# A change to a kernel

A Trainium2 kernel in raw Bass. Each change is traced through the code before it is run; then its result is given, and at the end why.

## The inputs

The reference program's inputs, by name, type and shape:

~~~text
x: float32 [8, 100, 256]
ctx_512: float32 [8, 361, 128]
L0_attn_Wk: float32 [256, 256]
L0_attn_bk: float32 [256]
L0_attn_Wv: float32 [256, 1024]
L0_attn_bv: float32 [1024]
L0_attn_Wf: float32 [1024, 256]
L0_attn_bf: float32 [256]
L0_xattn_Wq: float32 [256, 256]
L0_xattn_bq: float32 [256]
L0_xattn_Wk: float32 [128, 256]
L0_xattn_bk: float32 [256]
L0_xattn_Wv: float32 [128, 256]
L0_xattn_bv: float32 [256]
L0_ffn_W_shared: float32 [256, 256]
L0_ffn_b_shared: float32 [256]
L0_ffn_W_experts: float32 [8, 256, 256]
L0_ffn_b_experts: float32 [8, 256]
L0_ffn_W_router: float32 [8, 256]
L0_ffn_b_router: float32 [8]
L1_attn_w_qkv: float32 [768, 256]
L1_attn_w_proj: float32 [256, 256]
L1_attn_b_proj: float32 [256]
L1_xattn_Wq: float32 [256, 256]
L1_xattn_bq: float32 [256]
L1_xattn_Wk: float32 [128, 256]
L1_xattn_bk: float32 [256]
L1_xattn_Wv: float32 [128, 256]
L1_xattn_bv: float32 [256]
L1_xattn_Wo: float32 [256, 256]
L1_xattn_bo: float32 [256]
L1_ffn_centroids: float32 [8, 256]
L1_ffn_routing_bias: float32 [8]
L1_ffn_Wfc_r: float32 [8, 1024, 256]
L1_ffn_Wproj_r: float32 [8, 256, 1024]
L1_ffn_Wfc_sh: float32 [2, 1024, 256]
L1_ffn_Wproj_sh: float32 [2, 256, 1024]
L2_attn_w_qkv: float32 [256, 768]
L2_attn_b_qkv: float32 [768]
L2_attn_w_proj: float32 [256, 256]
L2_attn_b_proj: float32 [256]
L2_xattn_Wq: float32 [256, 1024]
L2_xattn_Wk: float32 [128, 1024]
L2_xattn_Wv: float32 [128, 1024]
L2_xattn_Wo: float32 [1024, 256]
L2_xattn_bo: float32 [256]
L2_ffn_w1_w: float32 [1024, 256]
L2_ffn_w1_s: float32 [1024]
L2_ffn_w2_w: float32 [1024, 256]
L2_ffn_w2_s: float32 [1024]
L2_ffn_h1_w: float32 [1024, 1024]
L2_ffn_h1_s: float32 [1024]
L2_ffn_h2_w: float32 [1024, 1024]
L2_ffn_h2_s: float32 [1024]
L2_ffn_w3_w: float32 [256, 1024]
L2_ffn_w3_s: float32 [256]
L3_attn_Wq: float32 [256, 256]
L3_attn_Wk: float32 [256, 64]
L3_attn_Wv: float32 [256, 64]
L3_attn_Wo: float32 [256, 256]
L3_xattn_Wq: float32 [256, 256]
L3_xattn_Wkv: float32 [512, 128]
L3_xattn_Wo: float32 [256, 256]
L3_ffn_gru_w_ih: float32 [3072, 256]
L3_ffn_gru_w_hh: float32 [3072, 1024]
L3_ffn_expr_w: float32 [1024, 256]
L3_ffn_ctx_w: float32 [1024, 256]
L3_ffn_ctx_b: float32 [1024]
L3_ffn_gate_w: float32 [8, 512, 256]
L3_ffn_up_w: float32 [8, 512, 256]
L3_ffn_down_w: float32 [8, 256, 512]
L3_ffn_shared_gate_w: float32 [512, 256]
L3_ffn_shared_up_w: float32 [512, 256]
L3_ffn_shared_down_w: float32 [256, 512]
~~~

## The kernel

This version passes the check below. Parts that the changes do not touch are left out, as marked.

~~~python
from contextlib import ExitStack, contextmanager
import numpy as np
import concourse.bass as bass
from concourse import mybir
F32 = mybir.dt.float32
I32 = mybir.dt.int32
BF16 = mybir.dt.bfloat16
ACT = mybir.ActivationFunctionType
ALU = mybir.AluOpType
AX = mybir.AxisListType.X
B, S, D, E = 8, 100, 256, 8
T = B * S
P = 128
C = D // P
NK, KR, KC = 361, 121, 3
# ... lines 16 to 66 left out
AT_PIECES = 0
# ... lines 68 to 76 left out
KINDS = dict(A=("first", "whole", "mixture", "turned", "cross"), B=("causal", "wide"), C=("band", "cross"))
ROUNDS = dict(causal=1, wide=8, first=1, whole=1, mixture=0, turned=1, cross=4, band=1)
TILES_OF = dict(causal=2, wide=8, first=2, whole=1, mixture=0, turned=1, cross=8, band=2)
MASKED_TILES = dict(causal=2, wide=0, first=2, whole=0, mixture=0, turned=0, cross=0, band=2)
SCALED = dict(causal=0, wide=8, first=0, whole=0, mixture=0, turned=1, cross=0, band=0)
PEAKS = dict(causal=0, wide=8, first=0, whole=1, mixture=0, turned=1, cross=0, band=0)
# ... lines 83 to 90 left out
        self.before, self.now = dict(d_evac=2, a_evac=2), {}
        self.lap, self.per, self.parity = None, {}, {"d": 0, "a": 0}
    def add(self, key, n=1):
# ... lines 94 to 120 left out
def build(nc, dram, out):
    with ExitStack() as ctx:
# ... lines 123 to 142 left out
        banks = ctx.enter_context(nc.psum_tensor("banks", [P, 8, 512], F32))
        turned = scratch("turned", (B, D * S))
# ... lines 145 to 197 left out
        earlier = arena[0:S, at_sort:at_sort + S]
# ... lines 199 to 212 left out
        whh = arena[:, AT_PIECES:AT_PIECES + 36864].bitcast(BF16).rearrange("p (u j c s n) -> p u j c s n", u=8, j=4, c=2, s=3)
# ... lines 214 to 224 left out
        hs_tops = state.bitcast(BF16).rearrange("p (i u r t) -> p i u r t", i=2, u=8, t=2)[:, :, :, :, 1]
# ... lines 226 to 233 left out
        gates_T = gru(2 * 384).rearrange("p (c m r) -> p c m r", c=2, m=12)
        pair_sum = gru(2 * 96).rearrange("p (c m b) -> p c m b", c=2, m=12)
        rest_sum = gru(2 * 64).rearrange("p (c m b) -> p c m b", c=2, m=8)
        pre = gru(2 * 64).rearrange("p (c m b) -> p c m b", c=2, m=8)
# ... lines 238 to 289 left out
        sorted_x = sorted_flat.rearrange("p (i w) -> p i w", i=ROW_RING)
        sorted_ids = sorted_flat.bitcast(I32).rearrange("p (i w) -> p i w", i=ROW_RING)[:, :, D:D + 1]
        assert 19200 + ROW_RING * (D + 1) <= 21400
        h3 = arena[:, 10240:13440].rearrange("p (f t) -> p f t", f=4)
        silu3 = arena[:, 13440:14240].rearrange("p (r t) -> p r t", r=2)
        at = 0
        def room(n, start=None):
            nonlocal at
            if start is not None:
                at = start
            a = arena[:, at:at + n]
            at += n
            return a
        def common(start):
            a = {}
            a["qA"] = room(4 * T, start).rearrange("p (c t) -> p c t", c=4)
            a["pT"] = room(H * KC * S)
            a["oT"] = room(8 * S)
            a["tops"] = room(4 * P)[0:S].rearrange("p (c n) -> p c n", c=4)
            a["sT"] = room(416)
            a["rec"] = room(13)
            a["R"] = room(416)
            return a
        mem = dict(A=common(WA_USED))
        here = mem["A"]
        here["ctx"] = room(B * NKP).rearrange("p (b k) -> p b k", b=B)
        here["vX"] = room(2 * KC * 512).rearrange("p (u c n) -> p u c n", u=2, c=KC)
        shared_at = at
        here["kS"] = room(4 * T).rearrange("p (c t) -> p c t", c=4)
        here["vA"] = room(2 * 1024).rearrange("p (u n) -> p u n", u=2)
        shared_end = at
        here["kX"] = room(3 * 4 * NK, shared_at).rearrange("p (u c k) -> p u c k", u=3, c=4)
        assert at <= shared_end
        ybv = room(D, shared_end)
        yq = room(4)
        yk = room(4)
        k1 = room(2 * C * NK).rearrange("p (u c k) -> p u c k", u=2, c=C)
        v1 = room(2 * KC * D).rearrange("p (u c n) -> p u c n", u=2, c=KC)
        P1 = here["pT"][0:S, 4000:4000 + 2 * NKP].rearrange("p (u k) -> p u k", u=2)
        gates4 = room(2 * P)[0:S].rearrange("p (g b e) -> p g b e", g=2, b=4)
        gT = room(2 * S).rearrange("p (g s) -> p g s", g=2)
        f_b4 = room(D)
        bf_row = room(D)[0:1]
        bo_row = room(D)[0:1]
        xbv = room(D)
        rtb = room(E)
        abv = room(8)
        ak = room(4)
        assert at <= ARENA, at
        mem["B"] = here = {}
        here["ctx"] = room(B * NKP, WB_USED).rearrange("p (b k) -> p b k", b=B)
        vbv = room(D)
        xbo_row = room(D)[0:1]
        cbq = room(4)
        cbk = room(4)
        here["tops"] = room(4 * P)[0:S].rearrange("p (c n) -> p c n", c=4)
        here["vC"] = room(2 * 512).rearrange("p (u n) -> p u n", u=2)
        here["sT"] = room(416)
        here["rec"] = room(13)
        here["R"] = room(416)
        here["oT"] = room(4 * S)
        oTw = room(8 * S)
        here["pT"] = room(H * S)
        pTw = room(2 * 2 * KC * S).rearrange("p (u i n) -> p u i n", u=2, i=2)
        Pw = room(4 * 2 * NKP)[0:S].rearrange("p (u i k) -> p u i k", u=4, i=2)
        kW = room(4 * NK).rearrange("p (u k) -> p u k", u=4)
        vW = room(2 * KC * 1024).rearrange("p (u c n) -> p u c n", u=2, c=KC)
        qk = room(2 * 8 * 4 * S).rearrange("p (g c t) -> p g c t", g=2, c=8)
        assert at <= AT_WORK2, at
        mem["C"] = common(WB_N + WC_N)
        here = mem["C"]
        here["kS"] = room(T)
        turn = room(2 * 8 * S).rearrange("p (u n) -> p u n", u=2)
        vS = room(B * P).rearrange("p (b n) -> p b n", b=B)
        wo_by_kv = room(4 * D, 36000).rearrange("p (c n) -> p c n", c=4)
        assert at <= ARENA, at
        here["kX"] = room(3 * 4 * NK, 0).rearrange("p (u c k) -> p u c k", u=3, c=4)
        here["vX"] = room(2 * KC * 512).rearrange("p (u c n) -> p u c n", u=2, c=KC)
        here["ctx"] = room(B * NKP).rearrange("p (b k) -> p b k", b=B)
        assert 7168 <= at - B * NKP and at <= AT_WC, at
# ... lines 370 to 376 stand in the diff
            "picked", "placed", "tiles_known", "zero_set", "xt_full", "xt_evac", "y_ready",
            "l_zero", "l_sorted", "l_held", "l_up0", "l_up1", "l_up2", "l_down0", "l_down1", "l_down2", "l_shared",
            "l_px0", "l_px1", "l_px2", "l_py0", "l_py1", "l_back0", "l_back1", "l_back2", "l_back3",
            "l_const", "l_scales", "l_x", "l_xb", "l_wv", "l_wf", "l_wa", "l_wb", "l_wc", "l_rb", "l_w2", "l_s0", "l_s1",
            "l_s2", "l_s3", "l_w3", "l_gru0", "l_gru1", "l_cw", "l_h0", "l_h1", "l_gu", "l_dn", "l_ew", "l_seen", "l_expr", "e_out0", "e_out1", "multiplied", "summed", "squared", "split", "l_split0", "l_split1", "l_split2", "split_out0", "split_out1",
            "o_turn", "l_out")
        sem = {name: ctx.enter_context(nc.semaphore(name)) for name in names}
        block = ctx.enter_context(nc.Block())
        RING = {"d": 4, "a": 6}
        MARK = {}
        UNIT = {}
        def load_of(stage, t):
            return 16 * (stage * sum(k % 3 == t % 3 for k in range(PAIR_TILES + 1)) + t // 3 + 1)
        def rows_of(stage, t, ring):
            return 16 * (stage * sum(k % ring == t % ring for k in range(PAIR_TILES)) + t // ring + 1)
        def kind_of(ph, i):
            return KINDS[ph][i // B] if 0 <= i < B * len(KINDS[ph]) else None
        def before(table, ph, i, own=0):
            n = own
            for p, kinds in KINDS.items():
                if p == ph:
                    return n + sum(table[kinds[m // B]] for m in range(i))
                n += B * sum(table[k] for k in kinds)
        def norms_before(ph, s, g):
            return 2 * sum(len(kinds) + 1 for p, kinds in KINDS.items() if p < ph) + 2 * s + g
        def next_at(ph):
            return items_of(ph) - 3, 1
        def items_of(ph):
            return B * len(KINDS[ph])
        def columns_of(b, n=1):
            return slice(b * S, (b + n) * S)
        def is_soon(ph, s):
            return s > 0 and out_lag(KINDS[ph][s - 1]) == 2
        def group_slot(ph, s, g):
            return B * s + 4 * g - 3 + (1 if is_soon(ph, s) else 0)
        def out_lag(kind):
            return 0 if kind == "mixture" else 2 if kind in ("turned", "first") else 1
        def unit_of(key):
            e, k = UNIT[key]
            return banks[:, 6 + e, :], "m_full%d" % e, "m_evac%d" % e, k
        def stored(i):
            return 16 * (i // 2 + 1)
        def drain_units(i, r):
            return {(15, r): range(3 * r, 3 * r + 3), (16, 0): range(12, 15), (16, 1): range(15, 18), (16, 2): range(18, 21), (16, 3): range(21, 24)
                    }.get((i, r), ())
        def gate_of(m):
            return 1 - m // 12, m % 12 // 4, m % 4
        def staged_at(m):
            c, g, k = gate_of(m)
            return staged[c][:, 4 * g + k]
        early_h = block_of(WB_USED, 8, HALF)
        def early_units(i, r):
            return {(38, 1): (0,), (38, 3): (1,), (39, 0): (2,), (39, 1): (3,), (39, 2): (4,), (39, 3): (5,), (40, 0): (6, 7)}.get((i, r), ())
        def key_chunk(c):
            return slice(120 * c, 120 * c + KR)
        EXACT = ((0, 121), (121, 241), (241, 361))
        def strip(j):
            return slice(32 * j, 32 * j + 32)
        def wa(name, *k):
            return cut(WA, AT_WA, name, *k)
        def wb(name, *k):
            return cut(WB, AT_WB, name, *k)
        def wc(name, *k):
            return cut(WC, AT_WC, name, *k)
        def like(dst, src):
            return src if len(dst.shape) == 2 else src.rearrange("p (a b) -> p a b", a=dst.shape[1])
        @block.tensor
        def _(pe):
            n = Count(pe, sem)
            def open_unit(ring):
                n.wait(ring + "_evac", n.got(ring + "_evac") - 1)
                bank = RING[ring] + n.parity[ring]
                n.parity[ring] ^= 1
                return banks[:, bank, :], n.add(ring + "_evac")
            def evacuated(ring, unit=None):
                n.wait(ring + "_evac", n.got(ring + "_evac") if unit is None else unit)
            def full(ring, last):
                last.then_inc(sem[ring + "_full"], 1)
                n.add(ring + "_full")
            def turn_rows(ring, src, chunks):
# ... lines 457 to 510 left out
            def group_work(ph, i, r):
                part = slice(r * P, (r + 1) * P)
                for s, kind in enumerate(KINDS[ph]):
                    for g in range(2):
# ... lines 515 to 518 left out
                        if kind == "band":
# ... lines 520 to 530 left out
                            if at_ == 1:
                                project_group(ph, ("q", r, 0), wc("wq", C)[:, :, part], s, g)
                                project_group(ph, ("q", r, 1), wc("wqs", C)[:, :, part], s, g)
                        if kind in ("first", "causal"):
# ... lines 535 to 538 left out
                            if at_ == 1:
                                project_group(ph, ("q", r), wq[:, :, part], s, g)
                        if kind == "wide" and at_ >= 0 and (at_, r) >= (0, 2) and (at_, r) < (2, 0):
                            lo, hi = ((0, 2), (2, 4), (4, 5), (5, 6), (6, 7), (7, 8))[4 * at_ + r - 2]
                            for c in range(lo, hi):
# ... lines 544 to 546 left out
                        if kind == "turned" and at_ == 1:
                            project_group(ph, ("q", r) if r < 2 else ("k", r - 2), wa("s_wqkv", C)[:, :, part], s, g)
# ... lines 549 to 670 left out
            def key_rows(ph, i, t):
# ... lines 672 to 676 left out
                if kind == "whole":
                    wait("sc_free", before(ROUNDS, ph, i + 1))
                    for c, (lo, hi) in enumerate(EXACT):
                        last = nc.tensor.transpose(banks[0:hi - lo, 4, columns_of(c)], P1[:, i % 2, lo:hi], ident[0:S, 0:S])
                elif kind == "turned":
# ... lines 682 to 726 left out
            def weighted_values(ph, i):
# ... lines 728 to 730 left out
                if kind == "turned":
# ... lines 732 to 735 left out
                elif kind == "whole":
                    need(ph, "vX", i, 1)
                    u, full_ = open_m(ph, "pv", i)
                    for c, (lo, hi) in enumerate(EXACT):
                        last = nc.tensor.matmul(u[0:S, 0:D], pT[0:hi - lo, columns_of(c)], v1[0:hi - lo, i % 2, c, :],
# ... lines 741 to 765 left out
            def out_product(ph, i):
# ... lines 767 to 776 left out
                elif kind == "turned":
# ... lines 778 to 814 left out
            def wide_step(ph, i, r, e):
# ... lines 816 to 832 left out
                if 0 <= p < 8 * B:
# ... lines 834 to 838 left out
                    for jj in range(2):
                        for c, (lo, hi) in enumerate(EXACT):
                            last = nc.tensor.transpose(banks[0:hi - lo, 4 + jj, columns_of(c)], Pw[:, p % 4, jj, lo:hi], ident[0:S, 0:S])
# ... lines 842 to 848 left out
                if 0 <= p - 1 < 8 * B:
# ... lines 850 to 856 left out
                    for c, (lo, hi) in enumerate(EXACT):
                        for jj in range(2):
                            head = 2 * u + jj
                            last = nc.tensor.matmul(wide_out[0][64 * jj:64 * jj + 64, columns_of(u % 4)],
                                                    vW[0:hi - lo, j % 2, c, 64 * head:64 * head + 64],
                                                    pTw[0:hi - lo, (p - 1) % 2, jj, columns_of(c)], start=c == 0, stop=c == KC - 1,
# ... lines 863 to 867 left out
            def stream(ph):
                for i in range(-3, items_of(ph) + 2):
# ... lines 870 to 881 left out
                    for r in range(4):
# ... lines 883 to 898 left out
                        if now in ("whole", "turned") and r == 1:
# ... lines 900 to 921 left out
                        if kind_of(ph, i - 2) == "turned" and r == 1:
# ... lines 923 to 929 left out
                        if kind_of(ph, i - 2) == "turned" and r == 2:
# ... lines 931 to 934 left out
                        if then in ("turned", "causal") and r == 2:
# ... lines 936 to 1036 left out
            evacuated("a")
            for b in range(1, B):
                shared_row(b)
            MARK["shared1_down"] = n.value("d_full", n.got("d_evac"))
            turn_pairs(0, 0)
            ups = []
            RING["a"] = 2
            for t in range(PAIR_TILES + 1):
                if t + 1 < PAIR_TILES:
                    turn_pairs(0, t + 1)
                if t < PAIR_TILES:
                    ups.append(pairs_up(t))
                if t >= 1:
                    pairs_down(t - 1, ups[t - 1])
            RING["a"] = 6
            pe.wait_ge(sem["l_up%d" % shared_slot], load_of(0, PAIR_TILES))
            features(up_w[shared_slot], range(16))
            evacuated("a")
            pe.wait_ge(sem["l_down%d" % shared_slot], load_of(0, PAIR_TILES))
            down(h0T, down_w[shared_slot], 8)
            pe.wait_ge(sem["l_wb"], 16 * 4)
            pe.wait_ge(sem["l_ctxs"], 32)
            stream("B")
            pe.wait_ge(sem["l_w2"], 32)
            for q, (f, half) in enumerate(TWO_HALVES):
                if q == 2:
                    turn_rest("B")
                all_features("a", [(w1[:, kk, f * P:(f + 1) * P], XNT[:, kk, :]) for kk in range(C)], half)
                all_features("d", [(w2[:, kk, f * P:(f + 1) * P], XNT[:, kk, :]) for kk in range(C)], half)
            evacuated("d")
            MARK["slots"] = []
            for i in range(16):
                source = h0T if i < 8 else h1T
                if i == 8:
                    evacuated("a")
                pe.wait_ge(sem["l_s%d" % (i % 4)], 16 * (i // 4 + 1))
                for half in range(2):
                    k = all_features("a", [(slots[i % 4][:, kk, :], source[:, kk, :]) for kk in range(8)], half)
                MARK["slots"].append(n.value("a_evac", k))
            evacuated("a")
            pe.wait_ge(sem["l_w3"], 32)
            down(h0T, w3, 8)
            pe.wait_ge(sem["l_wc"], 16)
            pe.wait_ge(sem["l_ctxs"], 48)
            pe.wait_ge(sem["l_wo"], 16 * 24)
            stream("C")
            turn_rest("C")
            def input_gates(units):
                for v, m in enumerate(units):
                    c, g, k = gate_of(m)
                    ring = "ad"[v % 2]
                    u, _ = open_unit(ring)
                    for kk in range(C):
                        last = nc.tensor.matmul(u[:, 0:4 * S], wih[c][:, kk, g, k, :], XNT[:, kk, columns_of(4, 4)],
                                                start=kk == 0, stop=kk == C - 1)
                    full(ring, last)
            def expressions(i):
                rows = min(P, T - i * P)
                for q, ring in enumerate("ad"):
                    u, _ = open_unit(ring)
                    for kk in range(C):
                        last = nc.tensor.matmul(u[0:rows, :], XNT[:, kk, i * P:i * P + rows], ew[:, kk, 512 * q:512 * q + 512],
                                                start=kk == 0, stop=kk == C - 1)
                    full(ring, last)
            MARK["xw"] = {key: n.value(key, n.got(key)) for key in ("d_evac", "a_evac")}
            input_gates(range(12))
            pe.wait_ge(sem["l_cw"], 32)
            pe.wait_ge(sem["zeroed"], 1)
            u, k = open_unit("d")
            for j in range(4):
                for kk in range(C):
                    nc.tensor.matmul(u[32 * j:32 * j + 32, 0:256], mean[:, kk, :], cw[:, kk, 256 * j:256 * j + 256],
                                     start=kk == 0, stop=False, skip_group_check=True)
                last = nc.tensor.matmul(u[32 * j:32 * j + 32, 0:256], ones8, cb[0:1, 256 * j:256 * j + 256],
                                        start=False, stop=True, skip_group_check=True)
            full("d", last)
            MARK["h0"] = n.value("d_evac", n.got("d_evac"))
            pe.wait_ge(sem["l_ew"], 16)
            for i in range(TILES):
                expressions(i)
# ... lines 1117 to 1127 stand in the diff
                pe.wait_ge(sem["picked"], lap + 1)
                chosen_l = work_l[:, 11, 0, :]
                nc.tensor.matmul(banks[0:ROWS, bank, 0:E], earlier_l, chosen_l, start=True, stop=True, skip_group_check=True)
                nc.tensor.matmul(banks[0:ROWS, bank, E:2 * E], ones[0:ROWS, 0:ROWS], chosen_l, start=True, stop=True, skip_group_check=True
                                 ).then_inc(sem["ranked"], 1)
# ... lines 1133 to 1142 stand in the diff
                for i in range(2):
                    step_of(i, 4 * t + 2 * i)
            for lap in range(1, LAPS):
                with pe.Fori(0, LAP // 2 - 1) as t:
                    for i in range(2):
                        step_of(i, 4 * t + (2 * LAP * lap + 2 * i))
                for i in range(2):
                    step_of(i, 2 * LAP * lap + 2 * (LAP - 2) + 2 * i)
                    if i == 0:
                        rank_lap(lap, 4)
            def penalty_sum():
                pe.wait_ge(sem["pen_in"], 1)
                nc.tensor.matmul(banks[0:S, 3, 0:1], ones[0:ROWS, 0:S], pen[0:ROWS, 8:9], start=True, stop=True).then_inc(sem["pen_full"], 1)
            def gated_up(t):
                pairs_ready(1, t)
                for u_, ring in enumerate("ad"):
                    u, k = open_unit(ring)
                    for f in range(4):
                        for kk in range(C):
                            last = nc.tensor.matmul(u[:, f * P:f * P + P], gate_up_w[t % 3][:, u_, kk, f * P:f * P + P], pair_xT[:, t % 2, kk, :],
                                                    start=kk == 0, stop=kk == C - 1, skip_group_check=True)
                    full(ring, last)
                MARK["up1"].append(n.value("d_full", k))
                return k
            def gated_down(t, k):
                evacuated("d", k)
                pe.wait_ge(sem["l_down%d" % (t % 3)], load_of(1, t))
                u, k = open_unit("d")
                for f in range(4):
                    last = nc.tensor.matmul(u[:, 0:D], pair_h[:, t % 2, f, :], small_down_w[t % 3][:, f, :], start=f == 0, stop=f == 3)
                full("d", last)
                MARK["down1"].append(n.value("d_full", k))
            def gated_features(i):
                for u_ in range(2):
                    f = i // 2
                    all_features("a", [(shared_gu[:, u_, kk, f * P:(f + 1) * P], XNT[:, kk, :]) for kk in range(C)], i % 2)
            pe.wait_ge(sem["l_gu"], 16)
            for i in range(7):
                gated_features(i)
            rank_lap(LAPS, 2)
            gated_features(7)
            def held_rows(batches):
                for b in batches:
                    tokens("d", [(h3[:, f, columns_of(b)], held_down[:, f, :]) for f in range(4)], D)
            pe.wait_ge(sem["l_held"], 16)
            pe.wait_ge(sem["prod_done"], 7)
            held_rows(range(4))
            pe.wait_ge(sem["prod_done"], 8)
            held_rows(range(4, 5))
            evacuated("a")
            turn_pairs(1, 0)
            ups = []
            for t in range(PAIR_TILES + 1):
                if t + 1 < PAIR_TILES:
                    turn_pairs(1, t + 1)
                if t < PAIR_TILES:
                    ups.append(gated_up(t))
                if t == 11:
                    penalty_sum()
                if t >= 1:
                    gated_down(t - 1, ups[t - 1])
            held_rows(range(5, B))
        @block.scalar
        def _(act):
            n = Count(act, sem)
            def take():
                n.next("a_full")
                bank = RING["a"] + n.parity["a"]
                n.parity["a"] ^= 1
                n.add("a_evac")
                return banks[:, bank, :]
            def evac(dst, rows, cols, func=ACT.Copy, scale=1.0):
                nc.scalar.activation(dst, like(dst, take()[0:rows, 0:cols]), func, scale=scale).then_inc(sem["a_evac"], 1)
            def taken(*key):
                u, full_, evac_, value = unit_of(key)
                act.wait_ge(sem[full_], value)
                return u, evac_
            def evacuate(dst, rows, cols, *key, func=ACT.Copy, bias=0.0, scale=1.0):
                u, evac_ = taken(*key)
                nc.scalar.activation(dst, u[0:rows, 0:cols], func, bias=bias, scale=scale).then_inc(sem[evac_], 1)
            def group_work(ph, i, r):
                qA = mem[ph].get("qA")
                for s, kind in enumerate(KINDS[ph]):
                    for g in range(2):
# ... lines 1227 to 1242 left out
                        if kind == "wide" and at_ >= 0 and (at_, r) >= (0, 2) and (at_, r) < (2, 0):
                            lo, hi = ((0, 2), (2, 4), (4, 5), (5, 6), (6, 7), (7, 8))[4 * at_ + r - 2]
                            for c in range(lo, hi):
# ... lines 1246 to 1254 left out
                        if kind == "turned" and at_ == 1:
# ... lines 1256 to 1286 left out
            def values_of(ph, i, half):
                lo, hi, rows = ((0, 2, 120), (2, 3, KR))[half]
                u, evac_ = taken(ph, "vX", i, half)
                dst = mem[ph]["vX"][0:rows, i % 2, lo:hi, :].rearrange("p c (h e) -> p c h e", h=H)[:, :, :, 0:HD]
                nc.scalar.activation(dst, u[0:rows, 0:(hi - lo) * D].rearrange("p (c h e) -> p c h e", h=H, e=HD), ACT.Copy
# ... lines 1292 to 1340 left out
            def stream(ph):
                nc.scalar.preload_act_table(ACT.Exp)
                for i in range(-3, items_of(ph) + 2):
# ... lines 1344 to 1351 left out
                    for r in range(4):
                        if now in ("first", "band", "causal") and r < 2:
                            exponentials(ph, i, r)
                        if then in ("whole", "turned") and r == 0:
                            row_exponentials(ph, i + 1)
                        if now in ("whole", "turned") and r == 1:
# ... lines 1358 to 1378 left out
                        if past == "turned" and r == 0:
# ... lines 1380 to 1383 left out
                        if kind_of(ph, i - 2) == "turned" and r == 1:
# ... lines 1385 to 1398 left out
                        if then in ("first", "turned") and r == 2:
# ... lines 1400 to 1452 left out
            act.wait_ge(sem["xw0"], 16)
# ... lines 1454 to 1459 left out
            act.wait_ge(sem["xw1"], 16)
# ... lines 1461 to 1463 left out
            def half_of(i, c, at_):
                k = 2 * i + c + 1
                act.wait_ge(sem["pre"], at_(4, k))
                nc.scalar.activation(rz[:, c], pre[:, c], ACT.Sigmoid).then_inc(sem["rz_done"], 1)
                nc.scalar.activation(omz[:, c], pre[:, c, 4:8], ACT.Sigmoid, scale=-1.0)
                act.wait_ge(sem["n_in"], at_(4, k))
                nc.scalar.activation(cand[:, c], t1[:, c], ACT.Tanh).then_inc(sem["n_done"], 1)
# ... lines 1471 to 1526 left out
        def _(dve):
            n = Count(dve, sem)
            steps = [0]
            def step(ins):
                steps[0] += 1
                ins.then_inc(sem["v_step"], 1)
                dve.wait_ge(sem["v_step"], steps[0])
# ... lines 1534 to 1541 left out
                dve.sem_clear(sem["v_step"])
# ... lines 1543 to 1546 left out
                    dve.sem_clear(sem["v_step"])
                    steps[0] = 0
            def take():
                n.next("d_full")
                bank = RING["d"] + n.parity["d"]
                n.parity["d"] ^= 1
                n.add("d_evac")
                return banks[:, bank, :]
# ... lines 1555 to 1627 left out
            def rotated(dst, key, scale, shift):
                rotations[0] += 1
                turn_c, turn_s = turn[:, rotations[0] % 2, 0:4 * S], turn[:, rotations[0] % 2, 4 * S:]
                for part, (name, t) in enumerate((("cos", turn_c), ("sin", turn_s))):
                    u, _ = taken(*key, part)
                    table = cst(name).unsqueeze(1).to_broadcast([P, 4, S])
                    emptied_now(nc.vector.scalar_tensor_tensor(kernel_rows(t, 4), kernel_rows(u, 4), scale, table, ALU.mult, ALU.mult),
                                *key, part)
# ... lines 1636 to 1697 left out
            def divided(ph, i):
# ... lines 1699 to 1705 left out
                elif kind != "turned":
# ... lines 1707 to 1780 left out
            def stream(ph):
                for i in range(-3, items_of(ph) + 2):
# ... lines 1783 to 1788 left out
                    for r in range(4):
# ... lines 1790 to 1809 left out
                        if then == "turned" and r == 1:
# ... lines 1811 to 1831 left out
                        if kind_of(ph, i - 2) == "turned" and r == 2:
# ... lines 1833 to 1923 left out
            def pair_tiles(stage, between=lambda t: None):
                def turned(t):
                    dve.wait_ge(sem["xt_full"], stage * PAIR_TILES + t + 1)
                    nc.vector.tensor_copy(pair_xT[:, t % 2].rearrange("p k t -> p (k t)"), banks[:, t % 2, 0:D]).then_inc(sem["xt_evac"], 1)
                turned(0)
                for t in range(PAIR_TILES + 1):
                    if t + 1 < PAIR_TILES:
                        turned(t + 1)
# ... lines 1932 to 1984 left out
                if q == 2:
                    n.add("a_evac", 4)
                n.next("a_evac")
                emptied(nc.vector.scalar_tensor_tensor(h0T[:, f, half * HALF:(half + 1) * HALF], take()[:, 0:HALF],
                                                       s2[:, 1, f:f + 1], silu2[:, q % 2, :], ALU.mult, ALU.mult))
            n.add("a_evac", 32)
            def split_weights(v):
                x, y = split_in[v % 3], split_out[v % 2].rearrange("p (c s g n) -> p s c g n", c=2, s=3, g=3)
                tops = x.bitcast(BF16).rearrange("p (g c n t) -> p c g n t", g=3, c=2, t=2)[:, :, :, :, 1]
                whole = x.rearrange("p (g c n) -> p c g n", g=3, c=2)
                dve.wait_ge(sem["l_split%d" % (v % 3)], 64 * (v // 3 + 1))
                if v >= 2:
                    dve.wait_ge(sem["split_out%d" % (v % 2)], 16 * (v // 2))
                for c in range(2):
                    nc.vector.tensor_copy(y[:, 0, c], tops[:, c])
                for c in range(2):
                    last = nc.vector.tensor_tensor(whole[:, c], whole[:, c], tops[:, c], ALU.subtract)
                step(last)
                for c in range(2):
                    nc.vector.tensor_copy(y[:, 1, c], tops[:, c])
                for c in range(2):
                    last = nc.vector.tensor_tensor(y[:, 2, c], whole[:, c], tops[:, c], ALU.subtract)
                last.then_inc(sem["split"], 1)
            for v in range(32):
                split_weights(v)
            dve.wait_ge(sem["l_w3"], 32)
            for b in range(B):
                xs = X[:, b * D:(b + 1) * D]
                emptied(nc.vector.tensor_tensor(y2[0:S, b % 2, :], take()[0:S, 0:D], w3s[0:S, :], ALU.mult))
                own()
                step(nc.vector.tensor_tensor(xs, xs, y2[0:S, b % 2, :], ALU.add))
                statistics(b)
            signal("set_open")
            stream("C")
            phase_over()
            norm_rest("C")
            n.wait("a_evac", n.got("a_evac"))
            step(nc.vector.memset(mean[:, :, :], 0.0))
            for kk in range(C):
                last = nc.vector.tensor_reduce(mean[:, kk, 0:B], XNT[:, kk, :].rearrange("p (b s) -> p b s", b=B), AX, ALU.add)
            step(last)
            nc.vector.tensor_scalar(mean[:, :, :], mean[:, :, :], 1.0 / S, None, ALU.mult).then_inc(sem["zeroed"], 1)
            def input_gates(units):
                for m in units:
                    emptied(nc.vector.tensor_copy(staged_at(m), take()[:, 0:4 * S].rearrange("p (b s) -> p b s", b=4)))
            def split_state(i, c):
                whole = lambda part: hs[:, i, 4 * c:4 * c + 4, B * part:B * part + B]
                tops = lambda part: hs_tops[:, i, 4 * c:4 * c + 4, B * part:B * part + B]
                step(nc.vector.tensor_tensor(whole(1), whole(0), tops(0), ALU.subtract))
                nc.vector.tensor_tensor(whole(2), whole(1), tops(1), ALU.subtract).then_inc(sem["h_turned"], 1)
            step(nc.vector.memset(state, 0.0))
            dve.wait_ge(sem["xw0"], 16)
            input_gates(range(1, 12, 2))
            emptied(nc.vector.transpose(hs[:, 1].rearrange("p u r -> p (u r)"), take()[:, 0:256]))
            own()
            for c in range(2):
                split_state(1, c)
            signal("h_new", 2)
            for j in range(2):
                signal("l_h%d" % j, 64)
            for i in range(TILES):
                rows = min(P, T - i * P)
                if i >= 2:
                    dve.wait_ge(sem["e_out%d" % (i % 2)], 16 * (i // 2))
                evac(expr_out[0:rows, i % 2, 512:1024], rows, 512)
            dve.wait_ge(sem["xw1"], 16)
            input_gates(range(13, 24, 2))
            n.add("a_evac", 12 + TILES)
            own()
            n.wait("a_evac", n.got("a_evac"))
            for i in range(2):
                nc.vector.tensor_copy(xin[i][:, 1, 0], staged[0][:, :, :, i]).then_inc(sem["l_x%d" % i], 16)
            settle()
            dve.sem_clear(sem["v_step"])
            steps[0] = 0
            def by_batch(a):
                return a.rearrange("p m (g b) -> p m g b", g=2)
            def step_of(i, at_):
                for c in range(2):
                    k = 2 * i + c + 1
# ... lines 2065 to 2076 stand in the diff
                    nc.vector.tensor_tensor(by_batch(t1[:, c]), by_batch(t1[:, c]), x_of(8, 12), ALU.add).then_inc(sem["n_in"], 1)
                    step(nc.vector.tensor_tensor(zh[:, c], rz[:, c, 4:8], hs[:, 1 - i, us, 0:B], ALU.mult))
                    dve.wait_ge(sem["n_done"], at_(4, k))
                    step(nc.vector.tensor_tensor(cand[:, c], cand[:, c], omz[:, c], ALU.mult))
                    step(nc.vector.tensor_tensor(hs[:, i, us, 0:B], cand[:, c], zh[:, c], ALU.add))
                    split_state(i, c)
                dve.wait_ge(sem["l_h%d" % i], at_(64, 64))
                for c in range(2):
                    last = nc.vector.transpose(h_rows[:, i, c, :].rearrange("p (b k) -> p b k", b=B),
                                               hs[:, i, 4 * c:4 * c + 4, 0:B].rearrange("p k b -> p b k"))
                last.then_inc(sem["h_new"], 2)
            def settled():
                settle()
                dve.sem_clear(sem["v_step"])
                steps[0] = 0
            def dots_of(k, chunk, at_):
                into = prod[at_]
                if k < 3:
                    x, y = ((expr, expr), (expr, seen), (seen, seen))[k]
                    last = nc.vector.tensor_tensor(into, x, y, ALU.mult)
                    if k == 1:
                        last.then_inc(sem["expr_used"], 1)
                        settle()
                    else:
                        step(last)
                    dst = dots[:, (1, 2, 0)[k], chunk, :]
                    m = E
                    last = nc.vector.tensor_reduce(dst, into[:, 0:m * ED].rearrange("p (o e d) -> p o e d", o=1, d=ED), AX, ALU.add)
                else:
                    pair_products(k - 2, at_)
                    pair_sums(k - 2, chunk, at_)
            def pair_products(s_, at_):
                m = E - s_
                step(nc.vector.tensor_tensor(prod[at_][:, 0:m * ED], seen[:, 0:m * ED], seen[:, s_ * ED:], ALU.mult))
            def pair_sums(s_, chunk, at_):
                m = E - s_
                nc.vector.tensor_reduce(gram[:, chunk, s_:s_ + (m - 1) * (E + 1) + 1:E + 1],
                                        prod[at_][:, 0:m * ED].rearrange("p (o e d) -> p o e d", o=1, d=ED), AX, ALU.add)
            def lap_tables():
                rank = cst("rank")[0:ROWS, :]
                causal = cst("causal")[0:ROWS, :]
                step(nc.vector.tensor_scalar(earlier_l, causal[:, 0:ROWS], -1.0, None, ALU.is_lt))
                later = gram.rearrange("p c q -> p (c q)")[:, 0:S]
                step(nc.vector.tensor_scalar(later, causal, -1.0, None, ALU.is_gt))
                step(nc.vector.tensor_reduce(ids_f[:, 0:1], later, AX, ALU.add))
                step(nc.vector.tensor_scalar(ids_f[:, 1:2], ids_f[:, 0:1], float(T - ROWS), None, ALU.add))
                step(nc.vector.tensor_scalar(ids_f[:, 0:1], ids_f[:, 0:1], float(-ROWS), None, ALU.add))
                step(nc.vector.tensor_scalar(base_l, rank, -float(CAP), float(E * CAP), ALU.mult, ALU.add))
                one = rank[0:1]
                nc.vector.tensor_scalar(count_l[:, 4], one, -float(CAP), float(E * CAP), ALU.mult, ALU.add)
                nc.vector.tensor_tensor(below_l, one.unsqueeze(1).to_broadcast([1, E, E]), one.unsqueeze(2).to_broadcast([1, E, E]), ALU.is_gt)
                nc.vector.tensor_scalar(steps_l, one, -float(P), float(E * P), ALU.mult, ALU.add)
                for k in range(3):
                    last = nc.vector.tensor_scalar(tile_no_l[:, k * E:k * E + E], one, -1.0, float(E * (k + 1)), ALU.mult, ALU.add)
                step(last)
            def nearer_roots():
                y, t, z = roots_l[:, 0], roots_l[:, 1], roots_l[:, 2]
                step(nc.vector.tensor_tensor(t, y, y, ALU.mult))
                step(nc.vector.tensor_tensor(t, t, z, ALU.mult))
                step(nc.vector.tensor_scalar(t, t, -0.5, 1.5, ALU.mult, ALU.add))
                step(nc.vector.tensor_tensor(y, y, t, ALU.mult))
            def first_roots(x):
                y, z = roots_l[:, 0], roots_l[:, 2]
                step(nc.vector.tensor_scalar(z, x, 1e-30, None, ALU.max))
                step(nc.vector.tensor_scalar(y.bitcast(I32), z.bitcast(I32), 1, None, ALU.arith_shift_right))
                step(nc.vector.tensor_scalar(y.bitcast(I32), y.bitcast(I32), -1.0, float(0x5F3759DF), ALU.mult, ALU.add))
                nearer_roots()
            def last_roots(x):
                nearer_roots()
                nearer_roots()
                step(nc.vector.tensor_tensor(roots_l[:, 1], x, roots_l[:, 0], ALU.mult))
            def norms_of(chunk):
                first_roots(dots[:, 0:2, chunk, :])
                last_roots(dots[:, 0:2, chunk, :])
            def inverses_of(chunk):
                w = lambda i: work_l[:, i]
                inv = r_inv[:, chunk, :]
                step(nc.vector.tensor_scalar(w(2), roots_l[:, 1, 0], 1e-12, None, ALU.max))
                step(nc.vector.reciprocal(w(3), w(2)))
                step(nc.vector.tensor_copy(inv, w(3)))
# ... lines 2157 to 2193 left out
            def lap_placed(lap, bank):
                dve.wait_ge(sem["ranked"], lap)
                step(nc.vector.tensor_tensor(place_l, banks[0:ROWS, bank, 0:E], base_l, ALU.add))
                step(nc.vector.tensor_tensor(base_l, base_l, banks[0:ROWS, bank, E:2 * E], ALU.add))
# ... lines 2198 to 2209 left out
            dve.wait_ge(sem["xw1"], 32)
# ... lines 2211 to 2335 left out
        def _(pool):
            steps = [0]
            def step(ins):
                steps[0] += 1
                ins.then_inc(sem["g_step"], 1)
                pool.wait_ge(sem["g_step"], steps[0])
            def norm_group(ph, s, g):
                for part, (lo, hi) in enumerate(((4 * g, 4 * g + 3), (4 * g + 3, 4 * g + 4))):
                    pool.wait_ge(sem["known"], 2 * norms_before(ph, s, g) + part + 1)
                    x, y, t = stats[:, lo:hi, 7], rstd[:, lo:hi], rstd[:, B + lo:B + hi]
# ... lines 2346 to 2350 left out
                    for b in range(lo, hi):
# ... lines 2352 to 2375 left out
            for lo, hi in ((ident[:, 16:17], ident[:, 48:49]), (kone[:, :], ident[:, 80:81]), (kone[:, :], ident[:, 112:113])):
                step(nc.gpsimd.tensor_tensor(kone[:, :], lo, hi, ALU.add))
# ... lines 2378 to 2447 left out
        def _(sp):
# ... lines 2449 to 2483 left out
            turned_rows = turned.rearrange("b (c p s) -> b p c s", c=C, p=P)
            turned_back = turned.rearrange("b (s d) -> b s d", s=S)
# ... lines 2486 to 2595 left out
            sp.dma_start(mem["B"]["ctx"], ctx_rows).then_inc(sem["l_ctxs"], 16)
# ... lines 2597 to 2621 left out
            whh_rows = dram["whh"].rearrange("(v q) (j c o n) -> v q j c o n", v=4, j=4, c=2, o=4)
            def load_split(v):
                ub, j_out = v // 4, v % 4
                if v >= 2:
                    sp.wait_ge(sem["split"], max(v - 2, 1))
                for j in range(4):
                    sp.dma_start(split_in[v % 3][32 * j:32 * j + 32], whh_rows[ub % 4, :, j, ub // 4, j_out, :]).then_inc(sem["l_split%d" % (v % 3)], 16)
# ... lines 2629 to 2640 left out
            def load_whh_part(ub, j):
                sp.dma_start(whh[:, ub, j].rearrange("p c s n -> p (c s n)"), whh_parts[4 * ub + j]).then_inc(sem["l_whh"], 16)
            def load_whh(blocks):
                for ub in blocks:
                    for j in range(4):
                        load_whh_part(ub, j)
# ... lines 2647 to 2693 left out
            late = [(ub, j) for ub in (1, 2, 3, 7) for j in range(4)]
            for i in range(TILES):
# ... lines 2696 to 2699 left out
                for ub, j in late[16 * i // TILES:16 * (i + 1) // TILES]:
                    if (ub, j) == (7, 0):
                        sp.wait_ge(sem["xw0"], 32)
                        sp.wait_ge(sem["xw1"], 16)
                        for k in range(2):
                            load_x(k, k, cells=((0, 0), (0, 1), (1, 1)))
                    load_whh_part(ub, j)
# ... lines 2707 to 2718 left out
            def transfers_of(row, i, at_, more=True):
                sp.wait_ge(sem["n_in"], at_(4, 2 * i + 2))
                if more:
                    load_x(row, i, 1)
                sp.wait_ge(sem["h_new"], at_(4, 2 * i + 4))
# ... lines 2724 to 2755 left out
            sp.wait_ge(sem["h_new"], 2 * S + 2)
# ... lines 2757 to 2760 left out
            sp.wait_ge(sem["h_turned"], 2 * S + 2)
# ... lines 2762 to 2803 left out
def layouts(a):
# ... lines 2805 to 2847 left out
    return dict(
# ... lines 2849 to 2856 left out
        whh=g(t("gru_w_hh")), wih=g(t("gru_w_ih")), ctx_w=rows_first(t("ctx_w").T), ctx_b=t("ctx_b")[None],
# ... lines 2858 to 2868 left out
~~~

## The check

Each version is built for the chip and then run in the instruction-level simulator with its race detector on. The run must end, and the outputs must be finite and agree with the reference within bounds. A version can fail by a data race, a semaphore race, a deadlock, NaN or inf, wrong values, a read of memory that it has not written, or a refusal by the build. The simulator fills memory that was never written with NaN and refuses most reads of bytes that still belong to an earlier tile.

## Change 1, to the kernel above

~~~diff
--- before.py
+++ after.py
@@ -370,7 +370,7 @@
         names = (
             "d_full", "d_evac", "a_full", "a_evac",
             "xn", "root_in", "root_out", "gate_d", "gate_e", "turn0", "turn1", "v_step", "a_step", "silu", "phase", "raw",
-            "gates0", "gates1", "pre", "rz_done", "n_in", "n_done", "h_new", "h_turned", "xw0", "xw1", "l_x0", "l_x1", "l_whh",
+            "gates0", "gates1", "new0", "pre", "rz_done", "n_in", "n_done", "h_new", "h_turned", "xw0", "xw1", "l_x0", "l_x1", "l_whh",
             "pen_in", "pen_full", "ranked", "seen_used", "expr_used", "scored", "zeroed", "l_xnr", "l_src", "l_fill", "l_tops", "l_pv0", "l_pv1", "l_fin0", "l_fin1", "l_fin2", "l_fin3", "l_pz0", "l_pz1", "l_pz2", "l_pz3", "l_pz4", "l_pz5", "l_pz6", "prod_done",
             "m_full0", "m_full1", "m_evac0", "m_evac1", "sc_full", "sc_free", "t_full", "t_masked", "t_free", "t_free_d", "ln", "known", "rotated", "set_open", "set_done", "y_set", "psum_set", "g_step", "peaks", "scaled", "divided", "gelu", "gates_ready", "doubled",
             "l_ctxs", "l_wo", "l_wa0", "l_small",
@@ -1117,11 +1117,11 @@
             input_gates(range(12, 24))
             evacuated("a")
             evacuated("d")
-            def gates(i, c, blocks, opens=False):
+            def gates(i, c, blocks, opens=False, lo=0, hi=384):
                 for ub in blocks:
                     for part in range(3):
                         for j in range(4):
-                            last = nc.tensor.matmul(banks[32 * j:32 * j + 32, 2 * c + i, 0:384], hs_tops[:, 1 - i, ub, :], whh[:, ub, j, c, part, :],
+                            last = nc.tensor.matmul(banks[32 * j:32 * j + 32, 2 * c + i, lo:hi], hs_tops[:, 1 - i, ub, :], whh[:, ub, j, c, part, lo:hi],
                                                     start=opens and ub == blocks[0] and part == 0, stop=ub == 7 and part == 2, skip_group_check=True)
                 return last
             def rank_lap(lap, bank):
@@ -1133,10 +1133,11 @@
             def step_of(i, turned):
                 pe.wait_ge(sem["h_turned"], turned + 1)
                 gates(i, 0, (0, 1, 2, 3), opens=True)
-                gates(i, 1, (0, 1), opens=True)
+                gates(i, 1, (0, 1, 2), opens=True)
                 pe.wait_ge(sem["h_turned"], turned + 2)
-                gates(i, 0, (4, 5, 6, 7)).then_inc(sem["gates0"], 1)
-                gates(i, 1, (2, 3))
+                gates(i, 0, (4, 5, 6, 7), lo=0, hi=256).then_inc(sem["gates0"], 1)
+                gates(i, 0, (4, 5, 6, 7), lo=256, hi=384).then_inc(sem["new0"], 1)
+                gates(i, 1, (3,))
                 gates(i, 1, (4, 5, 6, 7)).then_inc(sem["gates1"], 1)
             pe.wait_ge(sem["l_whh"], 16 * 32)
             with pe.Fori(0, LAP // 2) as t:
@@ -2065,12 +2066,18 @@
                     us = slice(4 * c, 4 * c + 4)
                     x_of = lambda lo, hi: xin[i][:, :, c, lo:hi, :].rearrange("p g m b -> p m g b")
                     dve.wait_ge(sem["gates%d" % c], at_(2, i + 1))
-                    step(nc.vector.transpose(gates_T[:, c].rearrange("p m r -> p (m r)"), banks[:, 2 * c + i, 0:384]))
-                    nc.vector.tensor_tensor(pair_sum[:, c], gates_T[:, c, :, 0:B], gates_T[:, c, :, B:2 * B], ALU.add)
+                    turned = lambda lo, hi: nc.vector.transpose(gates_T[:, c, lo:hi].rearrange("p m r -> p (m r)"), banks[:, 2 * c + i, 32 * lo:32 * hi])
+                    both = lambda lo, hi: nc.vector.tensor_tensor(pair_sum[:, c, lo:hi], gates_T[:, c, lo:hi, 0:B], gates_T[:, c, lo:hi, B:2 * B], ALU.add)
+                    step(turned(0, 12 if c else 8))
+                    both(0, 12 if c else 8)
                     if c == 0:
                         dve.wait_ge(sem["l_x%d" % i], at_(64, 64))
                     step(nc.vector.tensor_tensor(by_batch(rest_sum[:, c]), by_batch(gates_T[:, c, 0:8, 2 * B:3 * B]), x_of(0, 8), ALU.add))
                     nc.vector.tensor_tensor(pre[:, c], pair_sum[:, c, 0:8], rest_sum[:, c], ALU.add).then_inc(sem["pre"], 1)
+                    if c == 0:
+                        dve.wait_ge(sem["new0"], at_(2, i + 1))
+                        step(turned(8, 12))
+                        step(both(8, 12))
                     step(nc.vector.tensor_tensor(hn[:, c], pair_sum[:, c, 8:12], gates_T[:, c, 8:12, 2 * B:3 * B], ALU.add))
                     dve.wait_ge(sem["rz_done"], at_(4, k))
                     step(nc.vector.tensor_tensor(t1[:, c], rz[:, c, 0:4], hn[:, c], ALU.mult))
~~~

### Trace

1. The diff, hunk by hunk.
- Hunk 1: adds semaphore `new0`.
- Hunk 2: `gates` gains `lo, hi`, which slice the output `banks[32j:32j+32, 2c+i, lo:hi]` and the moving operand `whh[:, ub, j, c, part, lo:hi]`; defaults 0 and 384.
- Hunk 3: TensorE `step_of`. Block 2 of c=1 moves before the second `h_turned` wait. The c=0 blocks 4 to 7 split into columns 0:256 (increment `gates0`) and 256:384 (increment `new0`), both in bank `i`.
- Hunk 4: VectorE `step_of`. For c=0 the transpose reads bank `i` columns 0:256 after `gates0`, and columns 256:384 after `new0`; `pair_sum[:, 0]` is written as m 0:8 and 8:12. For c=1 the range stays 0:12.

2. Operands. `whh` is a bf16 view with n = 36864·2 / (8·4·2·3) = 384, so `lo:hi` of 0:256 and 256:384 lie inside it; the second starts at byte 512 of the row, element aligned. Outputs are 256 and 128 fp32 columns inside one 512-column bank. `gates_T` has m=12, r=32, so `turned(0, 8)` moves bank columns 0:256 and `turned(8, 12)` columns 256:384, in whole 32-wide blocks. Each transpose has one PSUM input on VectorE; `both` reads SBUF only. The name `turned` is assigned inside the VectorE `step_of` and shadows the outer scratch tensor only there. All operands are legal for their engines.

3. Accumulation bits in bank `2*0+i`. The opening call has `start=opens and ub == blocks[0] and part == 0`, true for ub=0, part=0, j=0..3: each clears its own quadrant and writes columns 0:384, setting those bits. Does the split reopen anything? Both new calls have `opens=False`, so no matmul starts; ub 4..7 add onto 0:256 and then onto 256:384. `stop=ub == 7 and part == 2` now fires twice per quadrant. The Trainium skill, "PSUM — Partial Sum Buffer", states that the last-matmul flag leaves the bits set. Every column still receives 8·3 = 24 terms.

4. The moved block 2 of c=1. It reads `hs_tops[:, 1-i, 2, :]` after `h_turned >= turned+1` only. `split_state(i, c)` writes `hs[:, i, 4c:4c+4]` and increments `h_turned` once, c=0 first. Before the loop `split_state(1, 0)` gives 1 and `split_state(1, 1)` gives 2. First step: turned=0, wait 1, blocks 0..3 of `hs[:, 1]` complete, block 2 among them. Step i=1: turned=2, wait 3, given by `split_state(0, 0)`. Last step (index S−1 = 99): turned=198, wait 199, the odd increment, again c=0. The read of block 2 is covered by `pe.wait_ge(sem["h_turned"], turned + 1)`. The c=1 group still sums 0,1,2 then 3 then 4..7, opening at `blocks[0]` = 0.

5. `new0` counts. TensorE increments it once per step, on the last matmul of the call, exactly as `gates0`. VectorE waits `at_(2, i + 1)` on both. `at_` is defined in lines left out; the same expression against the same one increment per step gives 1 at step 0, 2 at step 1, 100 at step 99. Can TensorE run a step ahead so another increment meets the wait? Step n+1 needs `h_turned` from `split_state(i, 0)` of step n, which VectorE issues after its `new0` wait. So the value cannot pass n+1 before that wait. Can the wait hang? The `new0` matmuls follow the `gates0` matmuls with no TensorE wait between them, so no cycle forms. Whether laps clear any of these semaphores is in lines left out; the printed TensorE `turned` values grow across laps.

6. VectorE neighbours, c=0. `both(0, 8)` reads `gates_T[:, 0, 0:8]`, written by `step(turned(0, 8))`, which waits for completion. `pre` reads `pair_sum[:, 0, 0:8]` after the `step` on `rest_sum`, which comes behind `both(0, 8)`. `step(turned(8, 12))` writes `gates_T[:, 0, 8:12]`; `step(both(8, 12))` reads it and writes `pair_sum[:, 0, 8:12]`; `hn` reads both after those two steps. Writers precede readers under each name. The previous step's readers of these slices finished through its later `step` calls. The two added `step` calls raise `v_step` and `steps[0]` together; the clear sites reset both.

7. Bank reuse across steps. TensorE rewrites bank `i` at step n+2 after `h_turned` from step n+1, which VectorE gives long after `step(turned(8, 12))` of step n completed. Bank `2+i` likewise. That order holds through `h_turned`.

8. Bank `i` within one step. Step 0, i=0, bank 0:
- TensorE: 48 matmuls (4 blocks · 3 parts · 4 quadrants) into columns 0:256; the last increments `gates0` to 1.
- TensorE, next in its queue with no wait: `gates(i, 0, (4, 5, 6, 7), lo=256, hi=384)`, 48 matmuls into bank 0, columns 256:384, partitions 32j:32j+32 for j=0..3, so all four quadrants.
- VectorE: `dve.wait_ge(sem["gates0"], ...)` passes at 1, then `turned(0, 8)` reads `banks[:, 0, 0:256]`, partitions 0 to 127.

Is the read ordered against those 48 writes? Read before writes would need a TensorE wait on something VectorE gives after the transpose; between the two calls in `step_of` there is none. Writes before read would need `new0`; VectorE waits on it only after the `pre` instruction, four instructions past the transpose. Before the change `gates0` hung on the last matmul into bank `i`, and TensorE went on to bank `2+i`; the split removes exactly that property.

Do the disjoint columns save it? The Trainium skill, "PSUM — Partial Sum Buffer", states that a TensorE write and a VectorE read on one bank and quadrant collide even at different columns, that colliding reads return wrong data, and that guards must go by bank and quadrant. A different quadrant would be safe, but the read spans all four and the writes cycle through all four. The two accesses are also released by the same event, the completion of the `gates0` matmul, so they overlap in time as well. The same happens in bank 1 at step 1, and at every step to 99.

9. The second read, `turned(8, 12)`, follows `new0`, the last write to bank `i`; TensorE is then in `gates(i, 1, (3,))` on bank `2+i`. For c=1, `turned(0, 12)` follows `gates1` on the last write to bank `2+i`, while TensorE may open step n+1 in banks `1-i` and `2+(1-i)`, both different. These reads are separated by bank.

10. Weighing. Operands, sums, semaphore counts and SBUF order close in steps 2 to 7 and 9. One fault stands: the VectorE read of bank `i` columns 0:256 is unordered with TensorE's writes to columns 256:384 of the same bank and quadrants. The lack of order holds on every schedule and is met in the first recurrence step. The remaining doubt is whether the detector judges PSUM by bank or by byte; the check names bank conflicts among data races. The forecast is a data race, a PSUM bank conflict on bank 0 at step 0.

Verdict before the run: it fails with a data race (chance of passing: 14 in 100).

### Result

The version failed with a data race.

~~~text
PsumBankConflict: PSUM bank conflict (core 0): DVE READ(banks) and the earlier PE WRITE(banks) both use PSUM bank 0, partitions 0-31, and nothing orders them: the earlier instruction is PE instruction #6624 and engine DVE is only synchronized with PE instructions through #6591.
Prior Instruction I-8381 :  PE Matmult out=[dt.float32@banks_set+256:[[4096, 32], [1, 128]]] in=[dt.bfloat16@arena_set+56320:[[90880, 128], [1, 128]], dt.bfloat16@arena_set+90753:[[90880, 128], [2, 32]]] start_tensor_calc=False stop_tensor_calc=False tile_size=(128, 32) tile_position=(0, 0) 
Current Instruction I-25772 : DVE StreamTranspose wait:S[gates0]>=1 out=[dt.float32@arena_set+43136:[[45440, 128], [1, 256]]] in=[dt.float32@banks_set:[[4096, 128], [1, 256]]]  update:S[v_step]++1
~~~

## Trying a fix

Step 8 found this. The DVE transpose released by `gates0` at 1 reads `banks` bank 0, columns 0:256, ordered only through PE #6591; PE #6624 writes column 256 onward on partitions 0-31. A repair must give the late columns another bank from their opening: bank 5, emptied by `evacuated("d")`.

~~~diff
--- before.py
+++ after.py
@@ -1122,5 +1122,5 @@
                     for part in range(3):
                         for j in range(4):
-                            last = nc.tensor.matmul(banks[32 * j:32 * j + 32, 2 * c + i, lo:hi], hs_tops[:, 1 - i, ub, :], whh[:, ub, j, c, part, lo:hi],
+                            last = nc.tensor.matmul(banks[32 * j:32 * j + 32, 5 if lo else 2 * c + i, lo:hi], hs_tops[:, 1 - i, ub, :], whh[:, ub, j, c, part, lo:hi],
                                                     start=opens and ub == blocks[0] and part == 0, stop=ub == 7 and part == 2, skip_group_check=True)
                 return last
@@ -1133,5 +1133,6 @@
             def step_of(i, turned):
                 pe.wait_ge(sem["h_turned"], turned + 1)
-                gates(i, 0, (0, 1, 2, 3), opens=True)
+                gates(i, 0, (0, 1, 2, 3), opens=True, lo=0, hi=256)
+                gates(i, 0, (0, 1, 2, 3), opens=True, lo=256, hi=384)
                 gates(i, 1, (0, 1, 2), opens=True)
                 pe.wait_ge(sem["h_turned"], turned + 2)
@@ -2067,5 +2068,5 @@
                     x_of = lambda lo, hi: xin[i][:, :, c, lo:hi, :].rearrange("p g m b -> p m g b")
                     dve.wait_ge(sem["gates%d" % c], at_(2, i + 1))
-                    turned = lambda lo, hi: nc.vector.transpose(gates_T[:, c, lo:hi].rearrange("p m r -> p (m r)"), banks[:, 2 * c + i, 32 * lo:32 * hi])
+                    turned = lambda lo, hi: nc.vector.transpose(gates_T[:, c, lo:hi].rearrange("p m r -> p (m r)"), banks[:, 5 if lo else 2 * c + i, 32 * lo:32 * hi])
                     both = lambda lo, hi: nc.vector.tensor_tensor(pair_sum[:, c, lo:hi], gates_T[:, c, lo:hi, 0:B], gates_T[:, c, lo:hi, B:2 * B], ALU.add)
                     step(turned(0, 12 if c else 8))
~~~

The first transpose now reads bank i while TensorE writes bank 5, and the second waits for `new0`. One bank serves every step: its next opening follows `h_turned`, which VectorE gives after the `step` on the second transpose. Both openings start their own bank, so each column keeps 24 terms. `rank_lap` in the loop uses bank 4. The remaining risk is a left-out user of bank 5 or a later race that the first message hid. Chance of passing: 85 in 100.

The patched version passed the check.

The run confirms that the patched version passes the check; it was not run on a chip. The patch cures the fault: `gates0` again sits on the last write to the bank that the first transpose reads. It keeps the early read and the moved block 2, gives up bank 5 during the recurrence, and adds 48 matmul calls to each step. That no left-out line uses bank 5 there was a guess. No hunk was tested alone. Another bank was not the only possible repair, as "must" above suggests: a VectorE wait on `new0` before the first transpose, which gives up the early read, or a TensorE wait between the two calls for that transpose would also order the accesses. Neither was run.

## Why change 1 failed

The rule comes from the Trainium skill, "PSUM — Partial Sum Buffer": two engines may not access one bank and quadrant unordered, even at different columns. Before the change `gates0` sat on the last write to bank `i` in the step, which protected the read. A chip would be harmed (not run): by that page such a collision raises `PSUM_COLLISION`, and the reader mostly gets wrong data.

The trace in hindsight. Step 8 decided it. One clause of step 10 is false: the check as printed lists data races but does not name bank conflicts among them; only the message shows that it counts them. A clause of step 8 is false too: the completion of the `gates0` matmul releases only the transpose, while TensorE's late writes follow in queue order and wait for nothing. A count in step 8 is loose: `pre` is the third compute instruction after the transpose.

The message settles step 10's doubt: between two engines the detector judges PSUM by bank and partitions, not by byte. It also confirms the first `gates0` wait value, 1.

Steps 4 and 5 rested on left-out lines for `LAP`, `LAPS` and `at_` (198, 199, 100), and step 6 for the `v_step` clears. The patched version keeps those waits and `step` calls, and its pass found no fault in them in the simulator. Step 8's repeat in bank 1 and at later steps was not run, since the failing run stopped at the first conflict.

To carry over. When two engines use one PSUM bank and quadrant, as when a matmul group is split by columns for an early read, check that every access of the one is ordered before or after every access of the other, whichever columns they touch. For an early read, each TensorE write to that bank and quadrant must come before the semaphore that releases the reader, or wait until the read is done; otherwise the later columns need another bank or a different quadrant.
